# Candidate-conditioned attention pooling over user histories with an MLP click score

A Trainium2 kernel in raw Bass, and a series of changes to it. Each change is traced through the code, then its result is given.

The kernel runs 64 units, each holding four pairs of users. Sync loads history into six slots, the tensor engine projects it into `hist_ps`, and the vector engine masks it into `kept`, a ring of 20 quads. Keys go through `key_ps` (the last unit's through `hist_ps`) to relu on the scalar engine. Every four units the tensor engine forms scores, the vector engine takes the maximum, the scalar engine the exponent, and gpsimd splits the normalised weights into three bf16 parts, which the tensor engine spreads into `attn_ps` so that the vector engine can sum them against `kept`, `DELAY` units later. A tail finishes the last superblock, with its split on the vector engine and its odd units spread into `key_ps`, and runs an MLP of three hidden layers in two column parts. All order between engines comes from counted semaphores.

## The inputs

The reference program's inputs, by name, type and shape:

~~~text
r_candidate_features: float32 [512, 128]
r_history_features: float32 [512, 200, 128]
r_history_length: int32 [512]
L0_rec_Wi: float32 [128, 64]
L0_rec_bi: float32 [64]
L0_rec_Wq: float32 [64, 64]
L0_rec_Wk: float32 [64, 64]
L0_rec_Wv: float32 [64]
L0_rec_W1: float32 [192, 128]
L0_rec_b1: float32 [128]
L0_rec_g1: float32 [128]
L0_rec_be1: float32 [128]
L0_rec_m1: float32 [128]
L0_rec_v1: float32 [128]
L0_rec_W2: float32 [128, 64]
L0_rec_b2: float32 [64]
L0_rec_g2: float32 [64]
L0_rec_be2: float32 [64]
L0_rec_m2: float32 [64]
L0_rec_v2: float32 [64]
L0_rec_W3: float32 [64, 32]
L0_rec_b3: float32 [32]
L0_rec_g3: float32 [32]
L0_rec_be3: float32 [32]
L0_rec_m3: float32 [32]
L0_rec_v3: float32 [32]
L0_rec_Wo: float32 [32, 1]
L0_rec_bo: float32 [1]
~~~

## The kernel

This version passes the check below.

~~~python
from contextlib import ExitStack
import concourse.bass as bass
from concourse import mybir
F32 = mybir.dt.float32
BF16 = mybir.dt.bfloat16
I32 = mybir.dt.int32
ALU = mybir.AluOpType
ACT = mybir.ActivationFunctionType
USERS, SEQ, FEAT, EMB = 512, 200, 128, 64
HID1, HID2, HID3 = 128, 64, 32
BN_EPS = 1e-05
MASKED = -1e30
HALF = USERS // 2
QUADS = HALF // 2
QCOLS = 2 * SEQ
UNITS = QUADS // 2
SB_QUADS = 8
SB_UNITS = SB_QUADS // 2
UNIT_PAIRS = 4
SUPERBLOCKS = QUADS // SB_QUADS
LAST = SUPERBLOCKS - 1
LOAD_SLOTS = 6
KEPT_SLOTS = 20
HID_SLOTS = 2 * SB_QUADS
DELAY = 7
SCORE_AT = SB_UNITS + 1
WARMUPS = 8
MORE_WARMUPS = 6
GAP_WARMUPS = 4
TAIL_WARMUPS = 6
COPIES = 3
TILE_ROWS = 8
FREE_AT = UNITS - DELAY
PART_UNITS = UNITS - 6
MLP_PARTS = (slice(0, UNIT_PAIRS * PART_UNITS), slice(UNIT_PAIRS * PART_UNITS, HALF))
PARAM_COLS = {}
_at = 0
for _name, _width in (("wi", EMB), ("wiT", FEAT), ("wk2", 2 * EMB), ("wq2", 2 * EMB), ("bi", 1), ("wv", 1),
                      ("keep1", 1), ("keep2", 1), ("row", 1), ("w1", 3 * HID1), ("w2", HID2), ("w3", HID3), ("wo", 1),
                      ("bo", 1), ("b", 3), ("g", 3), ("be", 3), ("m", 3), ("v", 3)):
    PARAM_COLS[_name] = (_at, _width)
    _at += _width
PARAMS = _at
EARLY = PARAM_COLS["w1"][0]
def build(nc, hist_dram, cand_dram, params_dram, lens_dram, out_dram):
    with ExitStack() as ctx:
        def sb(name, shape, dt=F32):
            return ctx.enter_context(nc.sbuf_tensor(name, shape, dt))
        def psum(name, shape):
            return ctx.enter_context(nc.psum_tensor(name, shape, F32))
        def sem(name):
            return ctx.enter_context(nc.semaphore(name))
        params = sb("params", [128, PARAMS])
        def param(name, rows=slice(0, 128)):
            at, width = PARAM_COLS[name]
            return params[rows, at:at + width]
        def key_weights(h):
            at = PARAM_COLS["wk2"][0]
            return params[64 * h:64 * h + 64, at:at + EMB]
        history = sb("history", [128, LOAD_SLOTS, 2, 4, SEQ])
        candT = sb("candT", [128, 2, QUADS, 2])
        row_item = sb("row_item", [128, 2 * TILE_ROWS, EMB])
        warmup = sb("warmup", [128, QCOLS], BF16)
        lens_raw = sb("lens_raw", [128, HALF + SUPERBLOCKS], I32)
        lens = sb("lens", [128, HALF + SUPERBLOCKS])
        pair_len = lens[:, 0:HALF]
        row_len = lens[:, HALF:HALF + SUPERBLOCKS]
        folded = sb("folded", [128, EMB])
        wv_rows = sb("wv_rows", [128, 2, 4, 32])
        cand = sb("cand", [128, HALF])
        query_bias = sb("query_bias", [128, 1])
        query = sb("query", [128, HALF])
        item = sb("item", [128, SEQ])
        spread = sb("spread", [128, 2 * TILE_ROWS, EMB], BF16)
        hidden = sb("hidden", [128, HID_SLOTS, 2, SEQ])
        kept = sb("kept", [128, KEPT_SLOTS, 2, SEQ])
        scratch = sb("scratch", [128, 2, 2, SEQ])
        mask_bias = sb("mask_bias", [128, 2, SEQ])
        scores = sb("scores", [128, 2, SEQ])
        neg_max = sb("neg_max", [128, 2])
        weights = sb("weights", [128, 2, SEQ])
        weight_sum = sb("weight_sum", [128, 2])
        inv_sum = sb("inv_sum", [128, 2])
        part_a = sb("part_a", [128, SEQ], BF16)
        part_b = sb("part_b", [128, SEQ], BF16)
        attn = sb("attn", [128, SEQ])
        rest = sb("rest", [128, SEQ])
        parts = sb("parts", [128, 2, SEQ], BF16)
        hist_sum = sb("hist_sum", [128, HALF])
        attended = sb("attended", [128, HALF])
        interest = sb("interest", [128, HALF])
        average = sb("average", [128, HALF])
        inv_len = sb("inv_len", [128, HALF])
        count = sb("count", [128, HALF])
        bn_scale = sb("bn_scale", [128, 3])
        bn_shift = sb("bn_shift", [128, 3])
        bn_power = sb("bn_power", [128, 3])
        x1 = sb("x1", [HID1, 2, HALF])
        x2 = sb("x2", [HID2, 2, HALF])
        x3 = sb("x3", [HID3, 2, HALF])
        table_loader = sb("table_loader", [1, 1])
        result = sb("result", [1, 2, HALF])
        hist_ps = psum("hist_ps", [128, 2, 512])
        key_ps = psum("key_ps", [128, 2, 512])
        score_ps = psum("score_ps", [128, 2, 512])
        attn_ps = psum("attn_ps", [128, 2, 512])
        w1 = param("w1").rearrange("p (c n) -> p c n", c=3)
        z1 = hist_ps[:, :, 0:HALF]
        z2, z3, z4 = (score_ps[0:n, bank, :].rearrange("p (h n) -> p h n", h=2)
                      for n, bank in ((HID2, 0), (HID3, 0), (1, 1)))
        def attn_banks(unit):
            return key_ps if unit >= FREE_AT and unit % 2 == 1 else attn_ps
        def key_banks(unit):
            return hist_ps if unit == UNITS - 1 else key_ps
        warmup_cleared = sem("warmup_cleared")
        early_landed = sem("early_landed")
        late_landed = sem("late_landed")
        cand_landed = sem("cand_landed")
        lens_landed = sem("lens_landed")
        batch_landed = [sem(f"batch_landed{i}") for i in range(LOAD_SLOTS)]
        first_quad_landed = sem("first_quad_landed")
        item_made = sem("item_made")
        row_item_made = sem("row_item_made")
        spread_made = sem("spread_made")
        wv_steps = sem("wv_steps")
        wv_ready = sem("wv_ready")
        lens_ready = sem("lens_ready")
        folded_product = sem("folded_product")
        folded_ready = sem("folded_ready")
        bias_product = sem("bias_product")
        bias_ready = sem("bias_ready")
        query_product = sem("query_product")
        query_ready = sem("query_ready")
        cand_product = sem("cand_product")
        cand_ready = sem("cand_ready")
        hist_ready = sem("hist_ready")
        masked_summed = sem("masked_summed")
        key_ready = sem("key_ready")
        relu_done = sem("relu_done")
        scored = sem("scored")
        mask_ready = sem("mask_ready")
        max_ready = sem("max_ready")
        exp_done = sem("exp_done")
        inv_ready = sem("inv_ready")
        split_steps = sem("split_steps")
        parts_ready = sem("parts_ready")
        attn_spread = sem("attn_spread")
        attn_summed = sem("attn_summed")
        bn_steps = sem("bn_steps")
        bn_ready = sem("bn_ready")
        count_ready = sem("count_ready")
        inv_len_ready = sem("inv_len_ready")
        mean_steps = sem("mean_steps")
        average_ready = sem("average_ready")
        interest_ready = sem("interest_ready")
        z1_ready = sem("z1_ready")
        x1_ready = sem("x1_ready")
        z2_ready = sem("z2_ready")
        x2_ready = sem("x2_ready")
        z3_ready = sem("z3_ready")
        x3_ready = sem("x3_ready")
        z4_ready = sem("z4_ready")
        result_ready = sem("result_ready")
        result_stored = sem("result_stored")
        block = ctx.enter_context(nc.Block())
        def wait(eng, semaphore, value):
            if value > 0:
                eng.wait_ge(semaphore, value)
        @block.sync
        def _(sp):
            def load(unit):
                wait(sp, hist_ready, 2 * (unit - LOAD_SLOTS + 1))
                slot = unit % LOAD_SLOTS
                sp.dma_start(history[:, slot, :, :, :].rearrange("f h p s -> f (h p s)"),
                             hist_dram[unit, :, :]).then_inc(batch_landed[slot], 16)
            hist_quads = hist_dram[0, :, :].rearrange("f (h p s) -> f h p s", h=2, p=4)
            sp.dma_start(history[:, 0, :, 0:2, :], hist_quads[:, :, 0:2, :]).then_inc(first_quad_landed, 16)
            sp.dma_start(history[:, 0, :, 2:4, :], hist_quads[:, :, 2:4, :]).then_inc(batch_landed[0], 16)
            sp.dma_start(candT[:, :, :, :].rearrange("f h g v -> f (h g v)"), cand_dram).then_inc(cand_landed, 16)
            for unit in range(1, UNITS):
                load(unit)
                if unit == LOAD_SLOTS - 1:
                    sp.dma_start(params[:, EARLY:PARAMS], params_dram[:, EARLY:PARAMS]).then_inc(late_landed, 16)
            sp.wait_ge(result_ready, 2)
            sp.dma_start(out_dram.rearrange("(a n) -> a n", a=1), result[:, :, :].rearrange("a h n -> a (h n)")).then_inc(result_stored, 16)
            sp.wait_ge(result_stored, 16)
        @block.gpsimd
        def _(pool):
            pool.iota(item[:, :], pattern=[[1, SEQ]], base=0, channel_multiplier=0,
                      allow_small_or_imprecise_dtypes=True).then_inc(item_made, 1)
            pool.iota(row_item[:, :, :], pattern=[[1, 2 * TILE_ROWS], [0, EMB]], base=0, channel_multiplier=0,
                      allow_small_or_imprecise_dtypes=True).then_inc(row_item_made, 1)
            pool.memset(wv_rows[:, :, :, :], 0.0).then_inc(wv_steps, 1)
            pool.wait_ge(wv_steps, 1)
            for v in range(2):
                wv_view = wv_rows[:, v, :, :].rearrange("p k (c n) -> p k c n", n=TILE_ROWS)
                for j in range(2):
                    rows = wv_view[64 * j:64 * j + 64, :, 0:COPIES, :]
                    pool.affine_select(out=rows, in_=rows, compare_op=ALU.not_equal, fill=1.0, base=j ^ v,
                                       pattern=[[2, 4], [0, COPIES], [-1, TILE_ROWS]],
                                       channel_multiplier=0).then_inc(wv_steps, 1)
            pool.wait_ge(wv_steps, 5)
            pool.wait_ge(early_landed, 16)
            pool.tensor_scalar(wv_rows[:, :, :, :], wv_rows[:, :, :, :], param("wv"), 1.0, ALU.mult, ALU.mult).then_inc(wv_ready, 1)
            pool.wait_ge(row_item_made, 1)
            pool.tensor_scalar(spread[:, :, :], row_item[:, :, :], param("row"), 1.0,
                               ALU.is_equal, ALU.mult).then_inc(spread_made, 1)
            def mask(j):
                wait(pool, max_ready, j - 1)
                pool.tensor_scalar(mask_bias[:, j % 2, :], item[:, :], row_len[:, j:j + 1], MASKED,
                                   ALU.is_ge, ALU.mult).then_inc(mask_ready, 1)
            def split(j):
                bank = j % 2
                done = 4 * j
                pool.wait_ge(inv_ready, j + 1)
                wait(pool, parts_ready, j)
                pool.tensor_scalar(attn[:, :], weights[:, bank, :], inv_sum[:, bank:bank + 1], 1.0,
                                   ALU.mult, ALU.mult).then_inc(split_steps, 1)
                pool.tensor_scalar(part_a[:, :], weights[:, bank, :], inv_sum[:, bank:bank + 1], param("keep1"),
                                   ALU.mult, ALU.mult).then_inc(split_steps, 1)
                pool.wait_ge(split_steps, done + 2)
                pool.tensor_tensor(rest[:, :], attn[:, :], part_a[:, :], ALU.subtract).then_inc(split_steps, 1)
                pool.wait_ge(split_steps, done + 3)
                pool.tensor_scalar(part_b[:, :], rest[:, :], param("keep2"), 1.0,
                                   ALU.mult, ALU.mult).then_inc(split_steps, 1)
                pool.wait_ge(split_steps, done + 4)
                wait(pool, attn_spread, SB_UNITS * (j - 1))
                pool.tensor_tensor(parts[:, bank, :], rest[:, :], part_b[:, :], ALU.subtract).then_inc(parts_ready, 1)
            pool.wait_ge(lens_ready, 1)
            mask(0)
            mask(1)
            pool.tensor_scalar(count[:, :], pair_len, float(SEQ), 0.0, ALU.min, ALU.max).then_inc(count_ready, 1)
            pool.wait_ge(late_landed, 16)
            pool.memset(bn_power[:, :], -0.5).then_inc(bn_steps, 1)
            pool.tensor_scalar(bn_scale[:, :], param("v"), BN_EPS, None, ALU.add).then_inc(bn_steps, 1)
            pool.tensor_tensor(bn_shift[:, :], param("b"), param("m"), ALU.subtract).then_inc(bn_steps, 1)
            pool.wait_ge(bn_steps, 3)
            pool.tensor_tensor(bn_scale[:, :], bn_scale[:, :], bn_power[:, :], ALU.pow).then_inc(bn_steps, 1)
            pool.wait_ge(bn_steps, 4)
            pool.tensor_tensor(bn_scale[:, :], bn_scale[:, :], param("g"), ALU.mult).then_inc(bn_steps, 1)
            pool.wait_ge(bn_steps, 5)
            pool.tensor_tensor(bn_shift[:, :], bn_shift[:, :], bn_scale[:, :], ALU.mult).then_inc(bn_steps, 1)
            pool.wait_ge(bn_steps, 6)
            pool.tensor_tensor(bn_shift[:, :], bn_shift[:, :], param("be"), ALU.add).then_inc(bn_ready, 1)
            for j in range(LAST):
                split(j)
                if j + 2 <= LAST:
                    mask(j + 2)
        @block.scalar
        def _(act):
            def relu(unit):
                act.wait_ge(key_ready, unit + 1)
                wait(act, scored, unit // SB_UNITS - 1)
                banks = key_banks(unit)
                for at in range(2):
                    g = 2 * unit + at
                    for v in range(2):
                        act.activation(hidden[:, g % HID_SLOTS, v, :], banks[:, v, at * SEQ:(at + 1) * SEQ], ACT.Relu,
                                       bias=query[:, 2 * g + v:2 * g + v + 1]).then_inc(relu_done, 1)
            def exponent(j):
                bank = j % 2
                act.wait_ge(max_ready, j + 1)
                wait(act, parts_ready, j - 1)
                act.activation(weights[:, bank, :], scores[:, bank, :], ACT.Exp, bias=neg_max[:, bank:bank + 1], scale=-1.0,
                               accum_out=weight_sum[:, bank:bank + 1]).then_inc(exp_done, 1)
            def mlp_stage(n, stage):
                pairs = MLP_PARTS[n]
                if stage == 1:
                    act.wait_ge(bn_ready, 1)
                    act.wait_ge(z1_ready, n + 1)
                    act.activation(x1[:, :, pairs], z1[:, :, pairs], ACT.Relu, bias=bn_shift[:, 0:1],
                                   scale=bn_scale[:, 0:1]).then_inc(x1_ready, 1)
                if stage == 2:
                    act.wait_ge(z2_ready, n + 1)
                    act.activation(x2[:, :, pairs], z2[:, :, pairs], ACT.Relu, bias=bn_shift[0:HID2, 1:2],
                                   scale=bn_scale[0:HID2, 1:2]).then_inc(x2_ready, 1)
                if stage == 3:
                    act.wait_ge(z3_ready, n + 1)
                    act.activation(x3[:, :, pairs], z3[:, :, pairs], ACT.Relu, bias=bn_shift[0:HID3, 2:3],
                                   scale=bn_scale[0:HID3, 2:3]).then_inc(x3_ready, 1)
                if stage == 4:
                    act.wait_ge(z4_ready, n + 1)
                    act.activation(result[:, :, pairs], z4[:, :, pairs], ACT.Sigmoid,
                                   bias=param("bo", slice(0, 1))).then_inc(result_ready, 1)
            act.dma_start(params[:, 0:EARLY], params_dram[:, 0:EARLY]).then_inc(early_landed, 16)
            act.dma_start(lens_raw[:, :], lens_dram).then_inc(lens_landed, 16)
            act.wait_ge(bias_product, 1)
            act.activation(query_bias[:, :], attn_ps[:, 1, 0:1], ACT.Copy).then_inc(bias_ready, 1)
            act.wait_ge(query_product, 1)
            act.wait_ge(bias_ready, 1)
            act.activation(query[:, :], attn_ps[:, 0, 0:HALF], ACT.Identity, bias=query_bias[:, 0:1]).then_inc(query_ready, 1)
            act.wait_ge(cand_product, 1)
            act.activation(cand[:, :], score_ps[:, 0, 0:HALF], ACT.Identity, bias=param("bi")).then_inc(cand_ready, 1)
            act.wait_ge(query_ready, 1)
            for unit in range(UNITS):
                j, at = divmod(unit + 1 - SCORE_AT, SB_UNITS)
                if at == 0 and j >= 0:
                    exponent(j)
                relu(unit)
            exponent(LAST)
            act.activation(table_loader[:, :], param("bo", slice(0, 1)), ACT.Sigmoid)
            for stage in range(1, 4):
                mlp_stage(0, stage)
            mlp_stage(1, 1)
            mlp_stage(1, 2)
            mlp_stage(0, 4)
            mlp_stage(1, 3)
            mlp_stage(1, 4)
        @block.tensor
        def _(pe):
            def keep_busy(bank=1):
                pe.matmul(score_ps[:, bank, 0:QCOLS], warmup[:, 0:128], warmup[:, :], start=True, stop=True)
            def queries():
                for name in ("wk2", "wq2"):
                    product = pe.matmul(attn_ps[:, 1, 0:1], param(name, slice(0, EMB)), param("bi", slice(0, EMB)),
                                        start=(name == "wk2"), stop=(name == "wq2"))
                product.then_inc(bias_product, 1)
                pe.wait_ge(cand_landed, 16)
                pe.wait_ge(folded_ready, 1)
                by_column = attn_ps[:, 0, 0:HALF].rearrange("p (g v) -> p g v", v=2)
                for v in range(2):
                    for j in range(2):
                        product = pe.matmul(by_column[64 * j:64 * j + 64, :, v], folded[:, :], candT[:, j ^ v, :, v],
                                            start=True, stop=True)
                product.then_inc(query_product, 1)
                for h in range(2):
                    product = pe.matmul(score_ps[64 * h:64 * h + 64, 0, 0:HALF], param("wi"),
                                        candT[:, h, :, :].rearrange("f g v -> f (g v)"), start=True, stop=True)
                product.then_inc(cand_product, 1)
            def project(g):
                unit, at = divmod(g, 2)
                slot = unit % LOAD_SLOTS
                if g == 0:
                    pe.wait_ge(first_quad_landed, 16)
                elif at == 0 or g == 1:
                    pe.wait_ge(batch_landed[slot], 16 * (unit // LOAD_SLOTS + 1))
                wait(pe, masked_summed, 2 * (g - 1))
                for h in range(2):
                    product = pe.matmul(hist_ps[64 * h:64 * h + 64, g % 2, 0:QCOLS], param("wi"),
                                        history[:, slot, h, 2 * at:2 * at + 2, :].rearrange("f p s -> f (p s)"),
                                        start=True, stop=True)
                product.then_inc(hist_ready, 1)
            def keys(unit):
                first = 2 * unit % KEPT_SLOTS
                pe.wait_ge(masked_summed, 4 * (unit + 1))
                if unit < UNITS - 1:
                    wait(pe, relu_done, 4 * unit)
                banks = key_banks(unit)
                for j in range(2):
                    for h in range(2):
                        product = pe.matmul(banks[64 * j:64 * j + 64, h ^ j, 0:QCOLS], key_weights(h),
                                            kept[64 * h:64 * h + 64, first:first + 2, h ^ j, :], start=True, stop=True)
                product.then_inc(key_ready, 1)
            def score(j, steps=range(SB_UNITS)):
                pe.wait_ge(relu_done, 2 * SB_QUADS * j + UNIT_PAIRS * steps.stop)
                wait(pe, max_ready, j - 1)
                for k in steps:
                    for c in range(4):
                        quad = (SB_QUADS * j + 2 * k + c // 2) % HID_SLOTS
                        product = pe.matmul(score_ps[32 * c:32 * c + 32, j % 2, 0:SEQ], wv_rows[:, c % 2, k, :],
                                            hidden[:, quad, c % 2, :], start=(k == 0), stop=(k == 3))
                if steps.stop == SB_UNITS:
                    product.then_inc(scored, 1)
            def spread_attn(unit):
                j, k = divmod(unit, SB_UNITS)
                if k == 0:
                    pe.wait_ge(parts_ready, j + 1)
                if unit == FREE_AT:
                    pe.wait_ge(relu_done, 4 * (UNITS - 1))
                else:
                    wait(pe, attn_summed, UNIT_PAIRS * (unit - 1 if unit > FREE_AT else unit))
                banks = attn_banks(unit)
                for v in range(2):
                    for at in range(2):
                        rows = slice(64 * at, 64 * at + 64)
                        for h in range(2):
                            product = pe.matmul(banks[64 * h:64 * h + 64, at, v * SEQ:(v + 1) * SEQ],
                                                spread[rows, TILE_ROWS * v + 2 * k + h, :], parts[rows, j % 2, :],
                                                start=True, stop=True)
                product.then_inc(attn_spread, 1)
            def mlp_stage(n, stage):
                pairs = MLP_PARTS[n]
                if stage == 0:
                    pe.wait_ge(late_landed, 16)
                    pe.wait_ge(average_ready, n + 1)
                    for c, x in ((1, cand), (2, average)):
                        for h in range(2):
                            rows = slice(64 * h, 64 * h + 64)
                            pe.matmul(z1[:, h, pairs], w1[rows, c, :], x[rows, pairs],
                                      start=(c == 1), stop=False, skip_group_check=True)
                if stage == 1:
                    pe.wait_ge(interest_ready, n + 1)
                    for h in range(2):
                        rows = slice(64 * h, 64 * h + 64)
                        product = pe.matmul(z1[:, h, pairs], w1[rows, 0, :], interest[rows, pairs],
                                            start=False, stop=True, skip_group_check=True)
                    product.then_inc(z1_ready, 1)
                if stage == 2:
                    pe.wait_ge(x1_ready, n + 1)
                    pe.matmul(z2[:, :, pairs], param("w2"), x1[:, :, pairs], start=True, stop=True).then_inc(z2_ready, 1)
                if stage == 3:
                    pe.wait_ge(x2_ready, n + 1)
                    pe.matmul(z3[:, :, pairs], param("w3", slice(0, HID2)), x2[:, :, pairs],
                              start=True, stop=True).then_inc(z3_ready, 1)
                if stage == 4:
                    pe.wait_ge(max_ready, SUPERBLOCKS)
                    pe.wait_ge(x3_ready, n + 1)
                    pe.matmul(z4[:, :, pairs], param("wo", slice(0, HID3)), x3[:, :, pairs],
                              start=True, stop=True).then_inc(z4_ready, 1)
            pe.wait_ge(warmup_cleared, 1)
            for _ in range(WARMUPS):
                keep_busy()
            pe.wait_ge(early_landed, 16)
            pe.matmul(attn_ps[:, 0, 0:EMB], param("wiT", slice(0, EMB)), param("wq2", slice(0, EMB))[:, 0:EMB],
                      start=True, stop=True).then_inc(folded_product, 1)
            for _ in range(MORE_WARMUPS):
                keep_busy()
            for unit in range(UNITS):
                project(2 * unit)
                if unit == 0:
                    for _ in range(GAP_WARMUPS):
                        keep_busy()
                project(2 * unit + 1)
                if unit == 0:
                    queries()
                j, at = divmod(unit - SCORE_AT, SB_UNITS)
                if at == 0 and j >= 0:
                    if j == 0:
                        pe.wait_ge(wv_ready, 1)
                        pe.wait_ge(cand_ready, 1)
                    score(j)
                if unit >= DELAY:
                    if unit == DELAY:
                        pe.wait_ge(spread_made, 1)
                        pe.wait_ge(query_ready, 1)
                    spread_attn(unit - DELAY)
                if unit >= 1:
                    keys(unit - 1)
            first = UNITS - DELAY
            score(LAST, range(0, 2))
            keys(UNITS - 1)
            spread_attn(first)
            spread_attn(first + 1)
            score(LAST, range(2, SB_UNITS))
            spread_attn(first + 2)
            mlp_stage(0, 0)
            mlp_stage(0, 1)
            pe.wait_ge(max_ready, LAST)
            for _ in range(TAIL_WARMUPS):
                keep_busy((LAST + 1) % 2)
            spread_attn(first + 3)
            spread_attn(first + 4)
            mlp_stage(0, 2)
            spread_attn(first + 5)
            mlp_stage(0, 3)
            spread_attn(first + 6)
            mlp_stage(1, 0)
            mlp_stage(0, 4)
            for stage in range(1, 5):
                mlp_stage(1, stage)
        @block.vector
        def _(dve):
            def masked_sum(g):
                dve.wait_ge(hist_ready, g + 1)
                wait(dve, attn_summed, 2 * (g - KEPT_SLOTS + 1))
                for u in range(2):
                    col = 2 * g + u
                    dve.scalar_tensor_tensor(out=kept[:, g % KEPT_SLOTS, u, :], in0=item[:, :], scalar=pair_len[:, col:col + 1],
                                             in1=hist_ps[:, g % 2, u * SEQ:(u + 1) * SEQ], op0=ALU.is_lt, op1=ALU.mult,
                                             accum_out=hist_sum[:, col:col + 1]).then_inc(masked_summed, 1)
            def attended_sum(unit, pairs=range(UNIT_PAIRS)):
                dve.wait_ge(attn_spread, unit + 1)
                banks = attn_banks(unit)
                for c in pairs:
                    at, v = divmod(c, 2)
                    q = 2 * unit + at
                    col = UNIT_PAIRS * unit + c
                    wait(dve, attn_summed, col - 3)
                    dve.tensor_tensor_reduce(scratch[:, at, v, :], banks[:, at, v * SEQ:(v + 1) * SEQ], kept[:, q % KEPT_SLOTS, v, :],
                                             1.0, 0.0, ALU.mult, ALU.add, attended[:, col:col + 1]).then_inc(attn_summed, 1)
            def maximum(j):
                bank = j % 2
                dve.wait_ge(scored, j + 1)
                dve.wait_ge(mask_ready, j + 1)
                wait(dve, exp_done, j - 1)
                dve.tensor_tensor_reduce(scores[:, bank, :], score_ps[:, bank, 0:SEQ], mask_bias[:, bank, :], -1.0, 3e38,
                                         ALU.add, ALU.min, neg_max[:, bank:bank + 1]).then_inc(max_ready, 1)
            def invert(j):
                bank = j % 2
                dve.wait_ge(exp_done, j + 1)
                dve.reciprocal(inv_sum[:, bank:bank + 1], weight_sum[:, bank:bank + 1]).then_inc(inv_ready, 1)
            def mean(n):
                pairs = MLP_PARTS[n]
                dve.wait_ge(masked_summed, pairs.stop)
                dve.scalar_tensor_tensor(out=average[:, pairs], in0=count[:, pairs], scalar=param("bi"),
                                         in1=hist_sum[:, pairs], op0=ALU.mult, op1=ALU.add).then_inc(mean_steps, 1)
                dve.wait_ge(mean_steps, 1 + n)
                dve.tensor_tensor(average[:, pairs], average[:, pairs], inv_len[:, pairs],
                                  ALU.mult).then_inc(average_ready, 1)
            def store_interest(n):
                pairs = MLP_PARTS[n]
                dve.wait_ge(attn_summed, pairs.stop)
                dve.tensor_scalar(interest[:, pairs], attended[:, pairs], param("bi"), None,
                                  ALU.add).then_inc(interest_ready, 1)
            dve.memset(warmup[:, :], 0.0).then_inc(warmup_cleared, 1)
            dve.wait_ge(folded_product, 1)
            dve.tensor_copy(folded[:, :], attn_ps[:, 0, 0:EMB]).then_inc(folded_ready, 1)
            dve.wait_ge(lens_landed, 16)
            dve.tensor_copy(lens[:, :], lens_raw[:, :]).then_inc(lens_ready, 1)
            dve.wait_ge(lens_ready, 1)
            dve.wait_ge(item_made, 1)
            for unit in range(UNITS):
                masked_sum(2 * unit)
                masked_sum(2 * unit + 1)
                j, at = divmod(unit - SCORE_AT, SB_UNITS)
                if at == 0 and j >= 0:
                    maximum(j)
                if unit >= DELAY:
                    attended_sum(unit - DELAY, (0, 1, 2))
                if at == 0 and j >= 0:
                    invert(j)
                if unit >= DELAY:
                    attended_sum(unit - DELAY, (3,))
                if unit == 3:
                    dve.reciprocal(inv_len[:, :], pair_len).then_inc(inv_len_ready, 1)
                if unit == PART_UNITS + 2:
                    dve.wait_ge(early_landed, 16)
                    dve.wait_ge(count_ready, 1)
                    dve.wait_ge(inv_len_ready, 1)
                    mean(0)
            first = UNITS - DELAY
            attended_sum(first)
            store_interest(0)
            mean(1)
            attended_sum(first + 1)
            maximum(LAST)
            attended_sum(first + 2)
            invert(LAST)
            bank = LAST % 2
            inverse = inv_sum[:, bank:bank + 1]
            done = 4 * LAST
            dve.wait_ge(parts_ready, LAST)
            dve.wait_ge(inv_ready, LAST + 1)
            dve.tensor_scalar(part_a[:, :], weights[:, bank, :], inverse, param("keep1"),
                              ALU.mult, ALU.mult).then_inc(split_steps, 1)
            dve.wait_ge(split_steps, done + 1)
            dve.scalar_tensor_tensor(out=rest[:, :], in0=weights[:, bank, :], scalar=inverse, in1=part_a[:, :],
                                     op0=ALU.mult, op1=ALU.subtract).then_inc(split_steps, 1)
            dve.wait_ge(split_steps, done + 2)
            dve.tensor_scalar(part_b[:, :], rest[:, :], param("keep2"), None, ALU.mult).then_inc(split_steps, 1)
            dve.wait_ge(split_steps, done + 3)
            dve.wait_ge(attn_spread, SB_UNITS * (LAST - 1))
            dve.tensor_tensor(parts[:, bank, :], rest[:, :], part_b[:, :], ALU.subtract).then_inc(parts_ready, 1)
            for unit in range(first + 3, UNITS):
                attended_sum(unit)
            store_interest(1)
def kernel(**inputs):
    import numpy as np
    import concourse.bacc as bacc
    from concourse.bass_utils import run_bass_kernel_spmd
    take = {name: np.ascontiguousarray(value) for name, value in inputs.items()}
    hist = take["r_history_features"].reshape(2, UNITS, 4, SEQ, FEAT).transpose(1, 4, 0, 2, 3)
    hist = np.ascontiguousarray(hist).reshape(UNITS, FEAT, 2 * 4 * SEQ)
    cand = take["r_candidate_features"].reshape(2, QUADS, 2, FEAT).transpose(3, 0, 1, 2)
    cand = np.ascontiguousarray(cand).reshape(FEAT, USERS)
    length = take["r_history_length"]
    lens = np.zeros((128, HALF + SUPERBLOCKS), length.dtype)
    lens[0:64, 0:HALF] = length[0:HALF]
    lens[64:128, 0:HALF] = length[HALF:USERS]
    rows = length.reshape(2, SUPERBLOCKS, SB_UNITS, 2, 2).transpose(3, 4, 2, 0, 1).reshape(4, TILE_ROWS, SUPERBLOCKS)
    row_view = lens[:, HALF:].reshape(4, 32, SUPERBLOCKS)
    for copy in range(COPIES):
        row_view[:, TILE_ROWS * copy:TILE_ROWS * (copy + 1)] = rows
    lens[:, HALF:] = row_view.reshape(128, SUPERBLOCKS)
    params = np.zeros((128, PARAMS), np.float32)
    def put(name, value, column=0, halves=1):
        at = PARAM_COLS[name][0] + column
        value = value.reshape(value.shape[0], -1)
        n, width = value.shape
        for h in range(halves):
            params[64 * h:64 * h + n, at:at + width] = value
    put("wi", take["L0_rec_Wi"])
    put("wiT", take["L0_rec_Wi"].T)
    for name, source in (("wk2", "Wk"), ("wq2", "Wq")):
        for copy in range(2):
            put(name, take[f"L0_rec_{source}"], copy * EMB, halves=2)
    for name, source in (("bi", "bi"), ("wv", "Wv")):
        put(name, take[f"L0_rec_{source}"], halves=2)
    row_copy = np.arange(128) % 32 // TILE_ROWS
    put("keep1", (row_copy >= 1).astype(np.float32))
    put("keep2", (row_copy >= 2).astype(np.float32))
    put("row", np.where(row_copy < COPIES, np.arange(128) // 32 % 2 * TILE_ROWS + np.arange(128) % TILE_ROWS, -1).astype(np.float32))
    for c in range(3):
        put("w1", take["L0_rec_W1"][EMB * c:EMB * (c + 1)], c * HID1, halves=2)
    put("w2", take["L0_rec_W2"])
    put("w3", take["L0_rec_W3"])
    put("wo", take["L0_rec_Wo"])
    put("bo", take["L0_rec_bo"])
    for layer in range(3):
        for name in ("b", "g", "be", "m", "v"):
            put(name, take[f"L0_rec_{name}{layer + 1}"], layer)
    nc = bacc.Bacc("TRN2", target_bir_lowering=False, num_devices=1)
    arrays = {"history_dram": hist, "candidates_dram": cand, "parameters_dram": params, "lengths_dram": lens}
    aps = [nc.dram_tensor(name, a.shape, mybir.dt.from_np(a.dtype), kind="ExternalInput").ap()
           for name, a in arrays.items()]
    out = nc.dram_tensor("probability", (USERS,), F32, kind="ExternalOutput").ap()
    build(nc, *aps, out)
    return run_bass_kernel_spmd(nc, [arrays], core_ids=[0]).results[0]["probability"]
~~~

## The check

Each version is built for the chip and then run in the instruction-level simulator with its race detector on. The run must end, and the outputs must be finite and agree with the reference within bounds. A version can fail by a data race (a PSUM bank conflict among them), a semaphore race, a deadlock, NaN or inf, wrong values, a read of memory that it has not written, or a refusal by the build. The simulator fills memory that was never written with NaN and refuses most reads of bytes that still belong to an earlier tile.

## Change 1, to the kernel above

~~~diff
--- before.py
+++ after.py
@@ -31,7 +31,8 @@
 COPIES = 3
 TILE_ROWS = 8
 FREE_AT = UNITS - DELAY
-PART_UNITS = UNITS - 6
+HELPED = (UNITS - 8, UNITS - 4, UNITS - 2)
+PART_UNITS = UNITS - 8
 MLP_PARTS = (slice(0, UNIT_PAIRS * PART_UNITS), slice(UNIT_PAIRS * PART_UNITS, HALF))
 PARAM_COLS = {}
 _at = 0
@@ -88,6 +89,9 @@
         parts = sb("parts", [128, 2, SEQ], BF16)
         hist_sum = sb("hist_sum", [128, HALF])
         attended = sb("attended", [128, HALF])
+        help_attn = sb("help_attn", [128, 2, SEQ])
+        help_product = sb("help_product", [128, 2, SEQ])
+        help_out = sb("help_out", [128, 2, SEQ])
         interest = sb("interest", [128, HALF])
         average = sb("average", [128, HALF])
         inv_len = sb("inv_len", [128, HALF])
@@ -146,6 +150,9 @@
         parts_ready = sem("parts_ready")
         attn_spread = sem("attn_spread")
         attn_summed = sem("attn_summed")
+        help_copied = sem("help_copied")
+        help_multiplied = sem("help_multiplied")
+        help_summed = sem("help_summed")
         bn_steps = sem("bn_steps")
         bn_ready = sem("bn_ready")
         count_ready = sem("count_ready")
@@ -163,6 +170,10 @@
         result_ready = sem("result_ready")
         result_stored = sem("result_stored")
         block = ctx.enter_context(nc.Block())
+        def helped_before(unit):
+            return sum(u < unit for u in HELPED)
+        def sums_before(unit):
+            return UNIT_PAIRS * unit - 2 * helped_before(unit)
         def wait(eng, semaphore, value):
             if value > 0:
                 eng.wait_ge(semaphore, value)
@@ -246,6 +257,11 @@
                 split(j)
                 if j + 2 <= LAST:
                     mask(j + 2)
+            for n, unit in enumerate(HELPED):
+                pool.wait_ge(help_copied, n + 1)
+                wait(pool, help_summed, 2 * n)
+                pool.tensor_tensor(help_product[:, :, :], help_attn[:, :, :], kept[:, (2 * unit + 1) % KEPT_SLOTS, :, :],
+                                   ALU.mult).then_inc(help_multiplied, 1)
         @block.scalar
         def _(act):
             def relu(unit):
@@ -359,8 +375,7 @@
                         quad = (SB_QUADS * j + 2 * k + c // 2) % HID_SLOTS
                         product = pe.matmul(score_ps[32 * c:32 * c + 32, j % 2, 0:SEQ], wv_rows[:, c % 2, k, :],
                                             hidden[:, quad, c % 2, :], start=(k == 0), stop=(k == 3))
-                if steps.stop == SB_UNITS:
-                    product.then_inc(scored, 1)
+                product.then_inc(scored, 1)
             def spread_attn(unit):
                 j, k = divmod(unit, SB_UNITS)
                 if k == 0:
@@ -368,7 +383,9 @@
                 if unit == FREE_AT:
                     pe.wait_ge(relu_done, 4 * (UNITS - 1))
                 else:
-                    wait(pe, attn_summed, UNIT_PAIRS * (unit - 1 if unit > FREE_AT else unit))
+                    last = unit - 2 if unit > FREE_AT else unit - 1
+                    wait(pe, attn_summed, sums_before(last + 1))
+                    wait(pe, help_copied, helped_before(last + 1))
                 banks = attn_banks(unit)
                 for v in range(2):
                     for at in range(2):
@@ -448,12 +465,17 @@
             pe.wait_ge(max_ready, LAST)
             for _ in range(TAIL_WARMUPS):
                 keep_busy((LAST + 1) % 2)
+            score(LAST)
             spread_attn(first + 3)
             spread_attn(first + 4)
+            mlp_stage(0, 0)
+            mlp_stage(0, 1)
+            spread_attn(first + 5)
+            spread_attn(first + 6)
             mlp_stage(0, 2)
-            spread_attn(first + 5)
+            spread_attn(first + 7)
             mlp_stage(0, 3)
-            spread_attn(first + 6)
+            spread_attn(first + 8)
             mlp_stage(1, 0)
             mlp_stage(0, 4)
             for stage in range(1, 5):
@@ -469,6 +491,8 @@
                                              in1=hist_ps[:, g % 2, u * SEQ:(u + 1) * SEQ], op0=ALU.is_lt, op1=ALU.mult,
                                              accum_out=hist_sum[:, col:col + 1]).then_inc(masked_summed, 1)
             def attended_sum(unit, pairs=range(UNIT_PAIRS)):
+                if unit in HELPED:
+                    pairs = range(2)
                 dve.wait_ge(attn_spread, unit + 1)
                 banks = attn_banks(unit)
                 for c in pairs:
~~~

The change lists three helped units in HELPED, adds help buffers and semaphores, a gpsimd product loop and new waits in spread_attn, lets every score call raise scored, and lengthens the PE tail. Two things are to be checked: whether help_copied and help_summed are raised as often as their waiters require, and whether the tail's score and spread_attn calls name each piece of work exactly once, within UNITS.

`help_copied` and `help_summed` are declared and waited for but never raised; the one `then_inc` on a help semaphore raises `help_multiplied`. `spread_attn(58)` has `last` = 56 and waits for `help_copied` ≥ 1, which nothing raises, so the tensor engine would park there. In the tail, the score of LAST is formed in two halves and then again whole. With `first` = 57, `spread_attn(first + 7)` and `spread_attn(first + 8)` name units 64 and 65, outside `UNITS`.

The vector loop breaks before that. Trip 63 calls `attended_sum(unit - DELAY, (0, 1, 2))` and then the same with `(3,)`, both for unit 56. That unit is in `HELPED`, so `pairs = range(2)` replaces both arguments and columns 224 and 225 are summed twice. Those sums wait for `spread_attn(56)`, which stands ahead of the parking call.

The first sum of column 224 writes `scratch[:, 0, 0, :]` and gives the 225th raise of `attn_summed`. The repeat writes the same row behind `attn_summed` ≥ 221, which does not cover it. The two writes race. Their bytes are equal, so this pair alone would not harm a chip.

Verdict: it fails with a data race.

Result: the version failed with a data race.

~~~text
RaceCondition: Single-core race (core 0)
WRITE(scratch) without proper synchronization with prior op WRITE(scratch) which is DVE instruction #756, but this WRITE is only synchronized with DVE instructions through #751.
Prior Instruction I-3863 : DVE TENSOR_TENSOR_REDUCE wait:S[attn_summed]>=221 out=[dt.float32@scratch_set:[[800, 128], [1, 200]], dt.float32@attended_set+224:[[256, 128], [1, 1]]] in=[dt.float32@attn_ps_set:[[1024, 128], [1, 200]], dt.float32@kept_set+4800:[[8000, 128], [1, 200]], 0, 1] isa_opcode=174 verify=True op_name=TENSOR_TENSOR_REDUCE rd1_en=True subdim=0 shape=CustomDveShape.TTSS imm2=0.0 row=2 perf_max=0 stateful=False 
[cut]
~~~

## Change 2, to the kernel above

~~~diff
--- before.py
+++ after.py
@@ -22,16 +22,17 @@
 LOAD_SLOTS = 6
 KEPT_SLOTS = 20
 HID_SLOTS = 2 * SB_QUADS
-DELAY = 7
+DELAY = 9
 SCORE_AT = SB_UNITS + 1
+MAX_AT = SCORE_AT + 1
 WARMUPS = 8
 MORE_WARMUPS = 6
 GAP_WARMUPS = 4
-TAIL_WARMUPS = 6
+TAIL_WARMUPS = 3
 COPIES = 3
 TILE_ROWS = 8
 FREE_AT = UNITS - DELAY
-PART_UNITS = UNITS - 6
+PART_UNITS = UNITS - 8
 MLP_PARTS = (slice(0, UNIT_PAIRS * PART_UNITS), slice(UNIT_PAIRS * PART_UNITS, HALF))
 PARAM_COLS = {}
 _at = 0
@@ -293,10 +294,10 @@
             act.activation(cand[:, :], score_ps[:, 0, 0:HALF], ACT.Identity, bias=param("bi")).then_inc(cand_ready, 1)
             act.wait_ge(query_ready, 1)
             for unit in range(UNITS):
-                j, at = divmod(unit + 1 - SCORE_AT, SB_UNITS)
+                j, at = divmod(unit + 1 - MAX_AT, SB_UNITS)
+                relu(unit)
                 if at == 0 and j >= 0:
                     exponent(j)
-                relu(unit)
             exponent(LAST)
             act.activation(table_loader[:, :], param("bo", slice(0, 1)), ACT.Sigmoid)
             for stage in range(1, 4):
@@ -351,16 +352,15 @@
                         product = pe.matmul(banks[64 * j:64 * j + 64, h ^ j, 0:QCOLS], key_weights(h),
                                             kept[64 * h:64 * h + 64, first:first + 2, h ^ j, :], start=True, stop=True)
                 product.then_inc(key_ready, 1)
-            def score(j, steps=range(SB_UNITS)):
-                pe.wait_ge(relu_done, 2 * SB_QUADS * j + UNIT_PAIRS * steps.stop)
+            def score(j):
+                pe.wait_ge(relu_done, 2 * SB_QUADS * (j + 1))
                 wait(pe, max_ready, j - 1)
-                for k in steps:
+                for k in range(4):
                     for c in range(4):
                         quad = (SB_QUADS * j + 2 * k + c // 2) % HID_SLOTS
                         product = pe.matmul(score_ps[32 * c:32 * c + 32, j % 2, 0:SEQ], wv_rows[:, c % 2, k, :],
                                             hidden[:, quad, c % 2, :], start=(k == 0), stop=(k == 3))
-                if steps.stop == SB_UNITS:
-                    product.then_inc(scored, 1)
+                product.then_inc(scored, 1)
             def spread_attn(unit):
                 j, k = divmod(unit, SB_UNITS)
                 if k == 0:
@@ -429,31 +429,32 @@
                         pe.wait_ge(wv_ready, 1)
                         pe.wait_ge(cand_ready, 1)
                     score(j)
+                if unit >= 1:
+                    keys(unit - 1)
                 if unit >= DELAY:
                     if unit == DELAY:
                         pe.wait_ge(spread_made, 1)
                         pe.wait_ge(query_ready, 1)
                     spread_attn(unit - DELAY)
-                if unit >= 1:
-                    keys(unit - 1)
             first = UNITS - DELAY
-            score(LAST, range(0, 2))
             keys(UNITS - 1)
             spread_attn(first)
             spread_attn(first + 1)
-            score(LAST, range(2, SB_UNITS))
             spread_attn(first + 2)
-            mlp_stage(0, 0)
-            mlp_stage(0, 1)
             pe.wait_ge(max_ready, LAST)
             for _ in range(TAIL_WARMUPS):
                 keep_busy((LAST + 1) % 2)
+            score(LAST)
             spread_attn(first + 3)
             spread_attn(first + 4)
+            mlp_stage(0, 0)
+            mlp_stage(0, 1)
+            spread_attn(first + 5)
+            spread_attn(first + 6)
             mlp_stage(0, 2)
-            spread_attn(first + 5)
+            spread_attn(first + 7)
             mlp_stage(0, 3)
-            spread_attn(first + 6)
+            spread_attn(first + 8)
             mlp_stage(1, 0)
             mlp_stage(0, 4)
             for stage in range(1, 5):
@@ -530,28 +531,33 @@
                     mean(0)
             first = UNITS - DELAY
             attended_sum(first)
+            attended_sum(first + 1)
             store_interest(0)
             mean(1)
-            attended_sum(first + 1)
+            attended_sum(first + 2)
             maximum(LAST)
-            attended_sum(first + 2)
+            attended_sum(first + 3)
             invert(LAST)
             bank = LAST % 2
             inverse = inv_sum[:, bank:bank + 1]
             done = 4 * LAST
             dve.wait_ge(parts_ready, LAST)
             dve.wait_ge(inv_ready, LAST + 1)
+            dve.tensor_scalar(attn[:, :], weights[:, bank, :], inverse, None, ALU.mult).then_inc(split_steps, 1)
             dve.tensor_scalar(part_a[:, :], weights[:, bank, :], inverse, param("keep1"),
                               ALU.mult, ALU.mult).then_inc(split_steps, 1)
-            dve.wait_ge(split_steps, done + 1)
-            dve.scalar_tensor_tensor(out=rest[:, :], in0=weights[:, bank, :], scalar=inverse, in1=part_a[:, :],
-                                     op0=ALU.mult, op1=ALU.subtract).then_inc(split_steps, 1)
+            attended_sum(first + 4, (0,))
             dve.wait_ge(split_steps, done + 2)
+            dve.tensor_tensor(rest[:, :], attn[:, :], part_a[:, :], ALU.subtract).then_inc(split_steps, 1)
+            attended_sum(first + 4, (1,))
+            dve.wait_ge(split_steps, done + 3)
             dve.tensor_scalar(part_b[:, :], rest[:, :], param("keep2"), None, ALU.mult).then_inc(split_steps, 1)
-            dve.wait_ge(split_steps, done + 3)
+            attended_sum(first + 4, (2,))
+            dve.wait_ge(split_steps, done + 4)
             dve.wait_ge(attn_spread, SB_UNITS * (LAST - 1))
             dve.tensor_tensor(parts[:, bank, :], rest[:, :], part_b[:, :], ALU.subtract).then_inc(parts_ready, 1)
-            for unit in range(first + 3, UNITS):
+            attended_sum(first + 4, (3,))
+            for unit in range(first + 5, UNITS):
                 attended_sum(unit)
             store_interest(1)
 def kernel(**inputs):
~~~

The change raises DELAY to 9, moves exponent behind relu and keys ahead of spread_attn, undivides score(LAST), and interleaves the last split with attended_sum on the vector engine. Two things are to be checked: whether each kept slot has been fully summed before masked_sum rewrites it under KEPT_SLOTS, and whether invert can wait for exp_done without holding up the work that exponent itself needs.

`masked_sum(g)` rewrites the slot of quad g − 20 and waits for `attn_summed` ≥ 2(g − 19), every sum through that quad. In trip u the larger wait, for g = 2u + 1, is 4u − 36. With DELAY 9 the earlier trips have issued the sums of units 0 to u − 10, which are 4(u − 9) = 4u − 36. The count is met exactly, and no sum it needs lies behind it.

`invert(j)` runs in trip 4j + 5, after `maximum(j)`. `exponent(j)` stands behind `relu(4j + 5)`, which needs `keys(4j + 5)` in the tensor engine's trip 4j + 6. That trip's two `project` calls and its `keys` need masked sums through quad 8j + 11, all issued before `invert(j)`. `keys` now precedes `spread_attn(4j - 3)`, the call that needs unit 4j − 4's fourth sum from behind `invert(j)`. So `exponent(j)` needs nothing that `invert(j)` holds up.

In the tail `spread_attn` covers 55 to 63, and `split_steps` rises from 60 through 61, 62, 63 and 64 against waits for 62, 63 and 64.

Verdict: it passes the check.

Result: the version passed the check.

## Change 3, on top of change 2

~~~diff
--- before.py
+++ after.py
@@ -32,6 +32,8 @@
 COPIES = 3
 TILE_ROWS = 8
 FREE_AT = UNITS - DELAY
+HELP_AT = FREE_AT + 1
+HELPED = UNITS - HELP_AT
 PART_UNITS = UNITS - 8
 MLP_PARTS = (slice(0, UNIT_PAIRS * PART_UNITS), slice(UNIT_PAIRS * PART_UNITS, HALF))
 PARAM_COLS = {}
@@ -89,6 +91,8 @@
         parts = sb("parts", [128, 2, SEQ], BF16)
         hist_sum = sb("hist_sum", [128, HALF])
         attended = sb("attended", [128, HALF])
+        help_product = sb("help_product", [128, 2, SEQ])
+        help_copy = sb("help_copy", [128, SEQ])
         interest = sb("interest", [128, HALF])
         average = sb("average", [128, HALF])
         inv_len = sb("inv_len", [128, HALF])
@@ -147,6 +151,8 @@
         parts_ready = sem("parts_ready")
         attn_spread = sem("attn_spread")
         attn_summed = sem("attn_summed")
+        help_multiplied = sem("help_multiplied")
+        help_summed = sem("help_summed")
         bn_steps = sem("bn_steps")
         bn_ready = sem("bn_ready")
         count_ready = sem("count_ready")
@@ -164,6 +170,8 @@
         result_ready = sem("result_ready")
         result_stored = sem("result_stored")
         block = ctx.enter_context(nc.Block())
+        def sums_before(unit):
+            return UNIT_PAIRS * unit - max(0, unit - HELP_AT)
         def wait(eng, semaphore, value):
             if value > 0:
                 eng.wait_ge(semaphore, value)
@@ -247,6 +255,12 @@
                 split(j)
                 if j + 2 <= LAST:
                     mask(j + 2)
+            for n in range(HELPED):
+                unit = HELP_AT + n
+                pool.wait_ge(attn_spread, unit + 1)
+                wait(pool, help_summed, n - 1)
+                pool.tensor_tensor(help_product[:, n % 2, :], attn_banks(unit)[:, 1, SEQ:2 * SEQ],
+                                   kept[:, (2 * unit + 1) % KEPT_SLOTS, 1, :], ALU.mult).then_inc(help_multiplied, 1)
         @block.scalar
         def _(act):
             def relu(unit):
@@ -285,6 +299,11 @@
                                    bias=param("bo", slice(0, 1))).then_inc(result_ready, 1)
             act.dma_start(params[:, 0:EARLY], params_dram[:, 0:EARLY]).then_inc(early_landed, 16)
             act.dma_start(lens_raw[:, :], lens_dram).then_inc(lens_landed, 16)
+            def help_sum(n):
+                col = UNIT_PAIRS * (HELP_AT + n) + UNIT_PAIRS - 1
+                act.wait_ge(help_multiplied, n + 1)
+                act.activation(help_copy[:, :], help_product[:, n % 2, :], ACT.Copy,
+                               accum_out=attended[:, col:col + 1]).then_inc(help_summed, 1)
             act.wait_ge(bias_product, 1)
             act.activation(query_bias[:, :], attn_ps[:, 1, 0:1], ACT.Copy).then_inc(bias_ready, 1)
             act.wait_ge(query_product, 1)
@@ -298,10 +317,19 @@
                 relu(unit)
                 if at == 0 and j >= 0:
                     exponent(j)
+            help_sum(0)
             exponent(LAST)
             act.activation(table_loader[:, :], param("bo", slice(0, 1)), ACT.Sigmoid)
-            for stage in range(1, 4):
-                mlp_stage(0, stage)
+            help_sum(1)
+            help_sum(2)
+            mlp_stage(0, 1)
+            help_sum(3)
+            help_sum(4)
+            mlp_stage(0, 2)
+            help_sum(5)
+            help_sum(6)
+            mlp_stage(0, 3)
+            help_sum(7)
             mlp_stage(1, 1)
             mlp_stage(1, 2)
             mlp_stage(0, 4)
@@ -368,7 +396,9 @@
                 if unit == FREE_AT:
                     pe.wait_ge(relu_done, 4 * (UNITS - 1))
                 else:
-                    wait(pe, attn_summed, UNIT_PAIRS * (unit - 1 if unit > FREE_AT else unit))
+                    last = unit - 2 if unit > FREE_AT else unit - 1
+                    wait(pe, attn_summed, sums_before(last + 1))
+                    wait(pe, help_multiplied, last + 1 - HELP_AT)
                 banks = attn_banks(unit)
                 for v in range(2):
                     for at in range(2):
@@ -470,13 +500,16 @@
                                              in1=hist_ps[:, g % 2, u * SEQ:(u + 1) * SEQ], op0=ALU.is_lt, op1=ALU.mult,
                                              accum_out=hist_sum[:, col:col + 1]).then_inc(masked_summed, 1)
             def attended_sum(unit, pairs=range(UNIT_PAIRS)):
+                if unit >= HELP_AT:
+                    pairs = [c for c in pairs if c < UNIT_PAIRS - 1]
                 dve.wait_ge(attn_spread, unit + 1)
                 banks = attn_banks(unit)
                 for c in pairs:
                     at, v = divmod(c, 2)
                     q = 2 * unit + at
                     col = UNIT_PAIRS * unit + c
-                    wait(dve, attn_summed, col - 3)
+                    if unit > 0:
+                        dve.wait_ge(attn_summed, sums_before(unit - 1) + c + 1)
                     dve.tensor_tensor_reduce(scratch[:, at, v, :], banks[:, at, v * SEQ:(v + 1) * SEQ], kept[:, q % KEPT_SLOTS, v, :],
                                              1.0, 0.0, ALU.mult, ALU.add, attended[:, col:col + 1]).then_inc(attn_summed, 1)
             def maximum(j):
@@ -500,7 +533,8 @@
                                   ALU.mult).then_inc(average_ready, 1)
             def store_interest(n):
                 pairs = MLP_PARTS[n]
-                dve.wait_ge(attn_summed, pairs.stop)
+                dve.wait_ge(attn_summed, sums_before(pairs.stop // UNIT_PAIRS))
+                wait(dve, help_summed, pairs.stop // UNIT_PAIRS - HELP_AT)
                 dve.tensor_scalar(interest[:, pairs], attended[:, pairs], param("bi"), None,
                                   ALU.add).then_inc(interest_ready, 1)
             dve.memset(warmup[:, :], 0.0).then_inc(warmup_cleared, 1)
@@ -512,16 +546,15 @@
             dve.wait_ge(item_made, 1)
             for unit in range(UNITS):
                 masked_sum(2 * unit)
+                j, at = divmod(unit - MAX_AT - 1, SB_UNITS)
+                if at == 0 and j >= 0:
+                    invert(j)
                 masked_sum(2 * unit + 1)
-                j, at = divmod(unit - SCORE_AT, SB_UNITS)
+                j, at = divmod(unit - MAX_AT, SB_UNITS)
                 if at == 0 and j >= 0:
                     maximum(j)
                 if unit >= DELAY:
-                    attended_sum(unit - DELAY, (0, 1, 2))
-                if at == 0 and j >= 0:
-                    invert(j)
-                if unit >= DELAY:
-                    attended_sum(unit - DELAY, (3,))
+                    attended_sum(unit - DELAY)
                 if unit == 3:
                     dve.reciprocal(inv_len[:, :], pair_len).then_inc(inv_len_ready, 1)
                 if unit == PART_UNITS + 2:
~~~

The change gives the fourth column of each unit from HELP_AT on to gpsimd for the product and scalar for the sum, and moves maximum and invert later. Two things are to be checked: whether gpsimd can reach every operand of its help_product multiply, attn_banks(unit) included, and whether sums_before, help_multiplied and help_summed cover every column before its bank is rewritten or store_interest reads it.

The new gpsimd loop begins at n = 0 with `unit` = `HELP_AT` = 56. Its output `help_product` and its second input `kept` are made by `sb`, in SBUF. Its first input is `attn_banks(unit)[:, 1, SEQ:2 * SEQ]`. Since 56 is even, `attn_banks` returns `attn_ps`; for odd units it returns `key_ps`. Both are made by `psum`. The Trainium skill's page "PSUM — Partial Sum Buffer" states that GpSimd can neither read nor write PSUM, and that the compiler refuses such an operand. The first `pool.tensor_tensor` of the loop therefore cannot be built.

The counts themselves close. `sums_before(64)` is 256 − 8 = 248, and `store_interest(1)` waits for 248 and for `help_summed` ≥ 8, one per helped unit. `spread_attn(58)`, the first to rewrite `attn_ps` after unit 56, waits for `sums_before(57)` = 227 and `help_multiplied` ≥ 1.

One more fault is present: each `help_sum` rewrites all of `help_copy`, and nothing orders it behind the `help_sum` before it. That race needs a run, and the refusal comes before any run.

Verdict: the build refuses it.

Result: the version was refused by the build.

~~~text
ValueError: I-410 (InstTensorTensor): ins[0], tensor 'attn_ps', is in PSUM, which the Pool engine (nc.gpsimd) cannot read or write, and the compiler refuses it. Issue this instruction on nc.vector or nc.scalar, or give it a tensor in SBUF
  line 646, in kernel: build(nc, *aps, out)
  line 196, in build: @block.gpsimd
  line 262, in _: pool.tensor_tensor(help_product[:, n % 2, :], attn_banks(unit)[:, 1, SEQ:2 * SEQ],
~~~

## Change 4, to the kernel above

~~~diff
--- before.py
+++ after.py
@@ -22,8 +22,9 @@
 LOAD_SLOTS = 6
 KEPT_SLOTS = 20
 HID_SLOTS = 2 * SB_QUADS
-DELAY = 7
+DELAY = 9
 SCORE_AT = SB_UNITS + 1
+MAX_AT = SCORE_AT + 1
 WARMUPS = 8
 MORE_WARMUPS = 6
 GAP_WARMUPS = 4
@@ -429,6 +430,8 @@
                         pe.wait_ge(wv_ready, 1)
                         pe.wait_ge(cand_ready, 1)
                     score(j)
+                if unit >= 1:
+                    keys(unit - 1)
                 if unit >= DELAY:
                     if unit == DELAY:
                         pe.wait_ge(spread_made, 1)
@@ -530,28 +533,33 @@
                     mean(0)
             first = UNITS - DELAY
             attended_sum(first)
+            attended_sum(first + 1)
             store_interest(0)
             mean(1)
-            attended_sum(first + 1)
+            attended_sum(first + 2)
             maximum(LAST)
-            attended_sum(first + 2)
+            attended_sum(first + 3)
             invert(LAST)
             bank = LAST % 2
             inverse = inv_sum[:, bank:bank + 1]
             done = 4 * LAST
             dve.wait_ge(parts_ready, LAST)
             dve.wait_ge(inv_ready, LAST + 1)
+            dve.tensor_scalar(attn[:, :], weights[:, bank, :], inverse, None, ALU.mult).then_inc(split_steps, 1)
             dve.tensor_scalar(part_a[:, :], weights[:, bank, :], inverse, param("keep1"),
                               ALU.mult, ALU.mult).then_inc(split_steps, 1)
-            dve.wait_ge(split_steps, done + 1)
-            dve.scalar_tensor_tensor(out=rest[:, :], in0=weights[:, bank, :], scalar=inverse, in1=part_a[:, :],
-                                     op0=ALU.mult, op1=ALU.subtract).then_inc(split_steps, 1)
+            attended_sum(first + 4, (0,))
             dve.wait_ge(split_steps, done + 2)
+            dve.tensor_tensor(rest[:, :], attn[:, :], part_a[:, :], ALU.subtract).then_inc(split_steps, 1)
+            attended_sum(first + 4, (1,))
+            dve.wait_ge(split_steps, done + 3)
             dve.tensor_scalar(part_b[:, :], rest[:, :], param("keep2"), None, ALU.mult).then_inc(split_steps, 1)
-            dve.wait_ge(split_steps, done + 3)
+            attended_sum(first + 4, (2,))
+            dve.wait_ge(split_steps, done + 4)
             dve.wait_ge(attn_spread, SB_UNITS * (LAST - 1))
             dve.tensor_tensor(parts[:, bank, :], rest[:, :], part_b[:, :], ALU.subtract).then_inc(parts_ready, 1)
-            for unit in range(first + 3, UNITS):
+            attended_sum(first + 4, (3,))
+            for unit in range(first + 5, UNITS):
                 attended_sum(unit)
             store_interest(1)
 def kernel(**inputs):
~~~

The change raises DELAY to 9, defines MAX_AT, adds a keys(unit - 1) call ahead of spread_attn in the PE loop, and interleaves the last split with attended_sum in the vector tail. Two things are to be checked: whether the tails reach every attn_spread and attn_summed count that attended_sum and store_interest await, and whether key_ps is written once per unit and not again before relu reads it.

With `first` = 55 the tensor tail still ends at `spread_attn(first + 6)`, unit 61, so `attn_spread` stops at 62 while `attended_sum(62)` awaits 63. `PART_UNITS` is still 58, so `store_interest(0)` awaits 4 × 58 = 232 sums. The vector engine has then issued units 0 to 56, 228 sums, and the rest stand behind that wait on its own queue. Both tails would hang, but only after trip 63.

`keys(unit - 1)` now stands twice in the tensor loop: the added call before `spread_attn` and the old one after it. In trip 1 no spread runs between them. The first `keys(0)` fills `key_ps` and raises `key_ready` to 1. The second waits only for `masked_summed` ≥ 4, already met; its `relu_done` wait is for 0 and is left out. It writes `key_ps` again.

`relu(0)` waits for `key_ready` ≥ 1 and reads `key_ps` bank 0 on all partitions, unordered against the second call's first matmul on partitions 0 to 63. The Trainium skill's page "PSUM — Partial Sum Buffer" calls this a collision, which harms a chip too. Trip 1 comes long before the tails.

Verdict: it fails with a data race.

Result: the version failed with a data race.

~~~text
PsumBankConflict: PSUM bank conflict (core 0): Activation READ(key_ps) and the earlier PE WRITE(key_ps) both use PSUM bank 2, partitions 0-31, and nothing orders them: the earlier instruction is PE instruction #40 and engine Activation is only synchronized with PE instructions through #39. Two engines may not access one 2048-byte PSUM bank within the same 32-partition quadrant at the same time, reads included and whether or not their bytes overlap (here partitions 0-63 on PE and 0-127 on Activation): the bank is one single-ported RAM per partition and the hardware does not arbitrate. On trn2 the NEFF runs to completion and NRT reports TRAINIUM_NC_ERROR_TYPE_PSUM_COLLISION (NRT_EXEC_COMPLETED_WITH_ERR, code 1004), a colliding read can return corrupted data and a colliding Activation or DVE write is mostly dropped; measured for every pairing of a PE write, an Activation read or write and a DVE read or write in one block, clean across quadrants and across banks. Order the two with a semaphore wait, or put them on different banks. (neuron-cc's scheduler fences such pairs, in a pass concourse does not run; Tile serializes the accesses to each PSUM bank.)
[cut]
~~~
